# Work-bank assignment of the last output-projection and attention stages, group flags on the PE transposes, and PE and mask ordering in the attention section

A Trainium2 kernel in raw Bass, reviewed for correctness before it was run.

## The reference

~~~python
import numpy as np
import jax
import jax.numpy as jnp
def _softmax(x, axis=-1):
    return jax.nn.softmax(x, axis=axis)
def _gelu(x):
    return jax.nn.gelu(x, approximate=True)
def _silu(x):
    return jax.nn.silu(x)
def _sigmoid(x):
    return jax.nn.sigmoid(x)
def _layernorm(x, axis=-1, eps=1e-05):
    m = jnp.mean(x, axis=axis, keepdims=True)
    v = jnp.var(x, axis=axis, keepdims=True)
    return (x - m) / jnp.sqrt(v + eps)
def _scatter_add(tgt, idx, src, axis=0):
    return tgt.at[idx].add(src)
def _segment_sum(src, seg, n):
    return jax.ops.segment_sum(src, seg, n)
kernel_name = 'mk_sandwich_d1_jaxref_r2_b83cda'
def setup_inputs(seed: int=0):
    np.random.seed(seed)
    _w = jnp.asarray
    def _L0_attn_setup():
        import jax, jax.numpy as jnp
        import numpy as np
        B, T, D = (2, 1024, 512)
        H = 16
        DH = D // H
        EPS = 1e-06
        def _feature_map(x):
            return jax.nn.elu(x) + 1.0
        key = jax.random.key(seed)
        ks = jax.random.split(key, 9)
        s = 0.02
        return {'x': jax.random.normal(ks[0], (B, T, D), dtype=jnp.float32), 'Wq': jax.random.normal(ks[1], (D, D), dtype=jnp.float32) * s, 'bq': jnp.zeros((D,), dtype=jnp.float32), 'Wk': jax.random.normal(ks[2], (D, D), dtype=jnp.float32) * s, 'bk': jnp.zeros((D,), dtype=jnp.float32), 'Wv': jax.random.normal(ks[3], (D, D), dtype=jnp.float32) * s, 'bv': jnp.zeros((D,), dtype=jnp.float32), 'Wo': jax.random.normal(ks[4], (D, D), dtype=jnp.float32) * s, 'bo': jnp.zeros((D,), dtype=jnp.float32)}
    _L0_attn_in = _L0_attn_setup()
    def _L0_ffn_setup():
        import jax, jax.numpy as jnp
        import numpy as np
        BLOCK_SIZE = 32
        FP6_E2M3_MAX = 7.5
        def _build_fp6_e2m3_grid():
            vals = set()
            for bits in range(64):
                s = bits >> 5 & 1
                e = bits >> 3 & 3
                m = bits & 7
                v = m / 8.0 if e == 0 else (1.0 + m / 8.0) * 2.0 ** (e - 1)
                vals.add(-v if s else v)
            return np.array(sorted(vals), dtype=np.float32)
        _GRID = jnp.asarray(_build_fp6_e2m3_grid())
        def _nearest_on_grid(x, grid):
            idx = jnp.clip(jnp.searchsorted(grid, x), 0, grid.shape[0] - 1)
            idx_lo = jnp.maximum(idx - 1, 0)
            v_hi = grid[idx]
            v_lo = grid[idx_lo]
            return jnp.where(jnp.abs(x - v_lo) <= jnp.abs(x - v_hi), v_lo, v_hi)
        def _mx_quantize(t, eps=1e-30):
            rows, K = t.shape
            blocks = t.reshape(rows, K // BLOCK_SIZE, BLOCK_SIZE)
            scales = jnp.maximum(jnp.max(jnp.abs(blocks), axis=-1) / FP6_E2M3_MAX, eps)
            q = _nearest_on_grid(blocks / scales[..., None], _GRID)
            return (q, scales)
        key = jax.random.key(seed)
        k1, k2, k3 = jax.random.split(key, 3)
        x = jax.random.normal(k1, (8, 4096, 512), dtype=jnp.float32)
        weight = jax.random.normal(k2, (512, 512), dtype=jnp.float32) * 0.02
        bias = jax.random.normal(k3, (512,), dtype=jnp.float32) * 0.02
        return {'x': x, 'weight': weight, 'bias': bias}
    _L0_ffn_in = _L0_ffn_setup()
    _d = {'L0_attn_x': _L0_attn_in['x'], 'L0_attn_Wq': _L0_attn_in['Wq'], 'L0_attn_bq': _L0_attn_in['bq'], 'L0_attn_Wk': _L0_attn_in['Wk'], 'L0_attn_bk': _L0_attn_in['bk'], 'L0_attn_Wv': _L0_attn_in['Wv'], 'L0_attn_bv': _L0_attn_in['bv'], 'L0_attn_Wo': _L0_attn_in['Wo'], 'L0_attn_bo': _L0_attn_in['bo'], 'L0_ffn_weight': _L0_ffn_in['weight'], 'L0_ffn_bias': _L0_ffn_in['bias']}
    _x0 = _d['L0_attn_x']
    _d['L0_attn_x'] = jax.random.normal(jax.random.fold_in(jax.random.key(seed), 1), (4, 4096, 512), dtype=_x0.dtype)
    del _x0
    return _d
def reference(L0_attn_x, L0_attn_Wq, L0_attn_bq, L0_attn_Wk, L0_attn_bk, L0_attn_Wv, L0_attn_bv, L0_attn_Wo, L0_attn_bo, L0_ffn_weight, L0_ffn_bias):
    def _L0_attn_ref(x, Wq, bq, Wk, bk, Wv, bv, Wo, bo):
        import jax, jax.numpy as jnp
        import numpy as np
        B, T, D = (2, 1024, 512)
        H = 16
        DH = D // H
        EPS = 1e-06
        def _feature_map(x):
            return jax.nn.elu(x) + 1.0
        b, t, d = x.shape
        q = (x @ Wq.T + bq).reshape(b, t, H, DH).transpose(0, 2, 1, 3)
        k = (x @ Wk.T + bk).reshape(b, t, H, DH).transpose(0, 2, 1, 3)
        v = (x @ Wv.T + bv).reshape(b, t, H, DH).transpose(0, 2, 1, 3)
        q = _feature_map(q)
        k = _feature_map(k)
        kv = jnp.einsum('bhtd,bhte->bhtde', k, v)
        kv_cum = jnp.cumsum(kv, axis=2)
        numerator = jnp.einsum('bhtd,bhtde->bhte', q, kv_cum)
        k_cum = jnp.cumsum(k, axis=2)
        denominator = jnp.einsum('bhtd,bhtd->bht', q, k_cum)
        denominator = jnp.maximum(denominator, EPS)[..., None]
        out = numerator / denominator
        out = out.transpose(0, 2, 1, 3).reshape(b, t, d)
        return out @ Wo.T + bo
    def _L0_ffn_ref(x, weight, bias):
        import jax, jax.numpy as jnp
        import numpy as np
        BLOCK_SIZE = 32
        FP6_E2M3_MAX = 7.5
        def _build_fp6_e2m3_grid():
            vals = set()
            for bits in range(64):
                s = bits >> 5 & 1
                e = bits >> 3 & 3
                m = bits & 7
                v = m / 8.0 if e == 0 else (1.0 + m / 8.0) * 2.0 ** (e - 1)
                vals.add(-v if s else v)
            return np.array(sorted(vals), dtype=np.float32)
        _GRID = jnp.asarray(_build_fp6_e2m3_grid())
        def _nearest_on_grid(x, grid):
            idx = jnp.clip(jnp.searchsorted(grid, x), 0, grid.shape[0] - 1)
            idx_lo = jnp.maximum(idx - 1, 0)
            v_hi = grid[idx]
            v_lo = grid[idx_lo]
            return jnp.where(jnp.abs(x - v_lo) <= jnp.abs(x - v_hi), v_lo, v_hi)
        def _mx_quantize(t, eps=1e-30):
            rows, K = t.shape
            blocks = t.reshape(rows, K // BLOCK_SIZE, BLOCK_SIZE)
            scales = jnp.maximum(jnp.max(jnp.abs(blocks), axis=-1) / FP6_E2M3_MAX, eps)
            q = _nearest_on_grid(blocks / scales[..., None], _GRID)
            return (q, scales)
        batch_shape = x.shape[:-1]
        in_features = x.shape[-1]
        x2 = x.astype(jnp.float32).reshape(-1, in_features)
        w2 = weight.astype(jnp.float32)
        xq, xs = _mx_quantize(x2)
        wq, ws = _mx_quantize(w2)
        xd = (xq * xs[..., None]).reshape(x2.shape)
        wd = (wq * ws[..., None]).reshape(w2.shape)
        out = xd @ wd.T + bias
        return out.reshape(*batch_shape, -1)
    x = L0_attn_x
    x = x + _layernorm(_L0_attn_ref(_layernorm(x, axis=-1), L0_attn_Wq, L0_attn_bq, L0_attn_Wk, L0_attn_bk, L0_attn_Wv, L0_attn_bv, L0_attn_Wo, L0_attn_bo), axis=-1)
    x = x + _layernorm(_L0_ffn_ref(_layernorm(x, axis=-1), L0_ffn_weight, L0_ffn_bias), axis=-1)
    return x
_drawn_inputs = setup_inputs
def setup_inputs(seed=0):
    import zlib
    import numpy as np
    out = dict(_drawn_inputs(seed))
    spreads = {'L0_attn_bq': (0.0, 2.0),
     'L0_attn_bk': (0.0, 2.0),
     'L0_attn_bv': (0.0, 0.1),
     'L0_attn_bo': (0.0, 0.1)}
    factors = {'L0_attn_Wq': 22.352, 'L0_attn_Wk': 5.803}
    for name, (base, spread) in spreads.items():
        noise = np.random.default_rng([zlib.crc32(name.encode()), seed]).standard_normal(out[name].shape)
        drawn = base * np.exp(spread * noise) if base else spread * noise
        out[name] = jnp.asarray(drawn.astype(out[name].dtype))
    for name, factor in factors.items():
        out[name] = (out[name] * factor).astype(out[name].dtype)
    return out
~~~

## The kernel before

This version passed the check below.

Parts that the change does not touch are left out, as marked.

~~~python
from contextlib import ExitStack
import concourse.bass as bass
from concourse import mybir
F32 = mybir.dt.float32
F32R = mybir.dt.float32r
FP8 = mybir.dt.float8e4
ALU = mybir.AluOpType
ACT = mybir.ActivationFunctionType
AX_X = mybir.AxisListType.X
P = 128
NSEQ, LEN, D = 4, 4096, 512
HEADS, DH = 16, 32
G = D // P
HPG = P // DH
TILES = LEN // P
ROWS = NSEQ * P
BLOCK = 32
NBLK = D // BLOCK
FP6_MAX = 7.5
MX_EPS = 1e-30
DEN_EPS = 1e-6
LN_EPS = 1e-5
FP8_SHIFT = 64.0
SEG = 4 + P
CARRY = 3
W0, W1, W2 = range(3)
BANK_ORDER = [
    (("o", 3), W0), (("xd", 0), W1), (("f", 0), W2), (("xd", 1), W1), (("f", 1), W0), (("xd", 2), W1),
    (("f", 2), W2), (("xd", 3), W1), (("v", 0), W0), (("den", 0), W2), (("kn", 0), W1), (("f", 3), W0),
    (("v", 1), W1), (("v", 2), W2), (("v", 3), W0), (("x", 0), W1), (("att", 0), W2),
    (("kn", 1), W0), (("o", 0), W1), (("x", 1), W0), (("att", 1), W2),
    (("kn", 2), W1), (("o", 1), W0), (("x", 2), W1), (("att", 2), W2),
    (("kn", 3), W0), (("x", 3), W1), (("o", 2), W0), (("att", 3), W2),
]
BANK_OF = dict(BANK_ORDER)
STAGES = [stage for stage, _ in BANK_ORDER]
def tile_of(stage):
    name, n = stage
    if name in ("xd", "f") or stage == ("o", 3):
        return -1
    return 1 if name == "x" else 0
def count(tile, n, per=4):
    return tile * per + n + 1
def build(nc, x, wq, wk, wv, wo, wf, bq, bk, bv, bo, bf, consts, out):
    ctx = ExitStack()
    with ctx:
        def sb(name, shape, dt=F32):
            return ctx.enter_context(nc.sbuf_tensor(name, shape, dt))
        def ps(name, shape):
            return ctx.enter_context(nc.psum_tensor(name, shape, F32))
        def sem(name):
            return ctx.enter_context(nc.semaphore(name))
        w_hi = {m: sb(f"w{m}_hi", [P, G, D], F32R) for m in "qkvof"}
        w_lo = {m: sb(f"w{m}_lo", [P, G, D], F32R) for m in "qkvof"}
        bias_q = sb("bias_q", [P, G])
        bias_k = sb("bias_k", [P, G])
        minus_bias_q = sb("minus_bias_q", [P, G])
        minus_bias_k = sb("minus_bias_k", [P, G])
        bias_v = sb("bias_v", [P, D])
        bias_o = sb("bias_o", [P, D])
        bias_f = sb("bias_f", [P, D])
        ident = sb("ident", [P, P])
        causal = sb("causal", [P, P])
        den_sel = sb("den_sel", [P, G, DH])
        bc_sel = sb("bc_sel", [P, G, P], F32R)
# ... lines 66 to 73 left out
        KT = sb("KT", [P, G, NSEQ, SEG])
        QT = sb("QT", [P, G, ROWS])
        V = sb("V", [P, NSEQ, D])
# ... lines 77 to 82 left out
        A = sb("A", [P, HPG, G, P])
        S = sb("S", [P, NSEQ, G, DH])
        past_att = sb("past_att", [P, NSEQ, HPG, P])
        oT_hi = sb("oT_hi", [P, G, P], F32R)
        oT_lo = sb("oT_lo", [P, G, P], F32R)
# ... lines 88 to 100 left out
        F_PLACE = [0, 1, 0, 2]
# ... lines 102 to 112 left out
        state_bank = ps("state_bank", [P, NSEQ, G, DH])
        score_bank = [ps(f"score{j}", [P, G, P]) for j in range(HPG)]
        ident_loaded = sem("ident_loaded")
        wf_loaded = sem("wf_loaded")
# ... lines 117 to 193 left out
        STAGE = {"k": V[:], "q": QT[:], "v": past_att[:].rearrange("p b j t -> p b (j t)"),
                 "o": kc[:].rearrange("p g b t -> p (g b t)")[:, 0:G * D].rearrange("p (g d) -> p g d", g=G)}
        W_DRAM = {"k": wk, "q": wq, "v": wv, "o": wo}
        W_ORDER = "kqov"
        N_SMALL = 7
        wf_bank = [work[0], work[1]]
        freed = {"x": (xT_set, 4), "v": (v_set, 4), "kn": (kn_set, 4), "o": (o_biased, 4), "xd": (xdT_set, 4),
                 "f": (f_biased, 4), "att": (oT_set, 4), "den": (den_clamped, 1)}
        def wait_apart(engine, semaphore, value):
            engine.wait_ge(semaphore, value)
            engine.sem_inc(passed, 1)
        def bank(stage):
            return work[BANK_OF[stage]]
        def by_group(flat):
            return flat.rearrange("p (g t) -> p g t", g=G)
        def had_before(stage, here, before):
            at = STAGES.index(stage)
            for back in range(1, at + len(STAGES) + 1):
                turns, other = (at - back) // len(STAGES), STAGES[(at - back) % len(STAGES)]
                if BANK_OF[other] == BANK_OF[stage] and tile_of(other) in (before if turns else here):
                    return other, turns
            return None
        def take(engine, i, stage, here, before):
            found = had_before(stage, here, before)
            if found is None:
                return
# ... lines 220 to 226 left out
        def kcq(ops, g):
            return ops.tensor_tensor(tokens(kc, g), tokens(kc, g), by_seq(QT[:, g, :]), ALU.mult)
        block = ctx.enter_context(nc.Block())
        @block.sync
        def _(sp):
# ... lines 232 to 246 left out
            def turn(i, prev, cur, nxt):
# ... lines 248 to 250 left out
                for b in range(NSEQ):
                    if prev:
                        store(i - 1, b)
                    if cur:
                        load_res(i, b)
            def load(dst, src, signal):
                sp.dma_start(dst, src).then_inc(signal, 16)
            load_x(0, 0)
            load_x(0, 1)
            load(ident[:], consts[:, 0:P], ident_loaded)
            load(STAGE["k"], W_DRAM["k"], w_loaded["k"])
            load(bias_q[:], bq, qk_bias_loaded)
# ... lines 263 to 268 left out
            load(STAGE["v"], W_DRAM["v"], w_loaded["v"])
            load(causal[:], consts[:, P:2 * P], small_loaded)
            load(den_sel[:].rearrange("p g s -> p (g s)"), consts[:, 2 * P:3 * P], small_loaded)
            load(x_res[:, 0, :], consts[:, 3 * P:3 * P + D], small_loaded)
            load(minus_low[:], consts[:, 3 * P + D:3 * P + D + 4], small_loaded)
            for dst, src in ((bias_v, bv), (bias_o, bo), (bias_f, bf)):
                load(dst[:], src.to_broadcast([P, D]), small_loaded)
            turn(0, False, True, True)
            for i in range(1, TILES - 1):
                turn(i, True, True, True)
            turn(TILES - 1, True, True, False)
            turn(TILES, True, False, False)
            for place, s in enumerate(f_place_free):
                sp.wait_ge(s, 16 * (1 + F_PLACE.count(place) * TILES))
        @block.tensor
        def _(pe):
            def product3(dst, st_hi, st_lo, mv_hi, mv_lo):
                for c in range(G):
                    nc.tensor.matmul(dst, st_hi(c), mv_hi(c), start=(c == 0), stop=False)
                    nc.tensor.matmul(dst, st_hi(c), mv_lo(c), start=False, stop=False)
                    last = nc.tensor.matmul(dst, st_lo(c), mv_hi(c), start=False, stop=(c == G - 1))
                return last
            def by_feature(m, g):
                cols = slice(g * P, (g + 1) * P)
                return product3(score_bank[g][:].rearrange("p g t -> p (g t)"),
                                lambda c: w_hi[m][:, c, cols], lambda c: w_lo[m][:, c, cols],
                                lambda c: xT_hi[:, c, :], lambda c: xT_lo[:, c, :])
            def by_row(m, b, hi, lo, cols):
                return product3(bank((m, b))[:], lambda c: hi[:, c, cols], lambda c: lo[:, c, cols],
                                lambda c: w_hi[m][:, c, :], lambda c: w_lo[m][:, c, :])
            def transposes(stage, src):
                for g in range(G):
                    last = nc.tensor.transpose(bank(stage)[:, g * P:(g + 1) * P], src(g), ident[:])
                return last
            def wf_transposes(g):
                if g < 2:
                    pe.wait_ge(wf_quantised, 4)
                else:
                    pe.wait_ge(wf_lo_set, g - 1)
                for c in range(G):
                    last = nc.tensor.transpose(wf_bank[g % 2][:, c * P:(c + 1) * P], A[:, c, g, :], ident[:])
                last.then_inc(wf_tr, 1)
            def weights(i, m):
                if isinstance(i, int) and i == 0:
                    pe.wait_ge(w_lo_set, 1 + W_ORDER.index(m))
            def turn(i, here, before):
                prev, cur, nxt = -1 in here, 0 in here, 1 in here
                first = isinstance(i, int) and i == 0
                def k(g):
                    if cur:
                        if g == 0:
                            pe.wait_ge(xT_set, count(i, 3))
                            weights(i, "k")
                        by_feature("k", g).then_inc(k_mm, 1)
                def q(g):
                    if cur:
                        pe.wait_ge(k_set, count(i, g))
                        weights(i, "q")
                        by_feature("q", g).then_inc(q_mm, 1)
                def v(b):
                    if cur:
                        take(pe, i, ("v", b), here, before)
                        if first and b == 0:
# ... lines 332 to 334 left out
                def denominators():
                    if cur:
# ... lines 337 to 341 left out
                        for g in range(G):
                            for b in range(NSEQ):
                                last = nc.tensor.matmul(bank(("den", 0))[b * DH:(b + 1) * DH, 0:P], den_sel[:, g, :],
                                                        kc[:, g, b, SEG - P:SEG], start=(g == 0), stop=(g == G - 1))
                        last.then_inc(den_mm, 1)
                def spread():
                    if cur:
# ... lines 349 to 351 left out
                        for g in range(G):
                            for b in range(NSEQ):
                                rows = slice(b * DH, (b + 1) * DH)
                                last = nc.tensor.matmul(score_bank[b][:, g, :], bc_sel[rows, g, :], rden[rows, :],
                                                        start=True, stop=True)
                                if g == G - 1:
                                    last.then_inc(bc_mm, 1)
                def scores(b):
                    if cur:
                        if b == 0:
                            pe.wait_ge(past_set, count(i, HPG - 1))
                        cols = slice(b * P, (b + 1) * P)
                        for g in range(G):
                            for j in range(HPG):
                                rows = slice(j * DH, (j + 1) * DH)
                                last = nc.tensor.matmul(score_bank[j][:, g, :], KT[rows, g, b, SEG - P:SEG],
                                                        QT[rows, g, cols], start=True, stop=True)
                                if g == G - 1:
                                    last.then_inc(score_mm, 1)
                def kn(b):
                    if cur:
                        take(pe, i, ("kn", b), here, before)
                        transposes(("kn", b), lambda g: KT[:, g, b, SEG - P:SEG]).then_inc(kn_tr, 1)
                def past_products():
                    if cur:
# ... lines 377 to 381 left out
                        for b in range(NSEQ):
                            for g in range(G):
                                for j in range(HPG):
                                    rows = slice(j * DH, (j + 1) * DH)
                                    last = nc.tensor.matmul(score_bank[j][g * DH:(g + 1) * DH, b, :], S[rows, b, g, :],
                                                            QT[rows, g, b * P:(b + 1) * P], start=True, stop=True)
                        last.then_inc(past_mm, 1)
                def attend(b):
                    if cur:
                        pe.wait_ge(a_set, count(i, b * HPG + HPG - 1, 16))
                        pe.wait_ge(v_set, count(i, b))
                        pe.wait_ge(seeded, count(i, b))
                        att = by_group(bank(("att", b))[:])
                        for j in range(HPG):
                            for g in range(G):
                                feats = slice((g * HPG + j) * DH, (g * HPG + j + 1) * DH)
                                last = nc.tensor.matmul(att[g * DH:(g + 1) * DH, j, :], V[:, b, feats],
                                                        A[:, j, g, :], start=False, stop=True,
                                                        skip_group_check=True)
                        last.then_inc(att_mm, 1)
                def state(b):
                    if cur:
# ... lines 404 to 406 left out
                        for g in range(G):
                            for j in range(HPG):
                                feats = slice((g * HPG + j) * DH, (g * HPG + j + 1) * DH)
                                last = nc.tensor.matmul(state_bank[j * DH:(j + 1) * DH, b, g, :], Kn[:, feats],
                                                        V[:, b, feats], start=False, stop=True,
                                                        skip_group_check=True)
                        last.then_inc(st_mm, 1)
                def x_transposes(b):
                    if nxt:
# ... lines 416 to 439 left out
                f(0)
                k(3)
                xd_transposes(1)
                q(0)
                q(1)
                f(1)
                xd_transposes(2)
                if first:
                    wf_transposes(0)
                    wf_transposes(1)
                q(2)
                q(3)
                if first:
                    wf_transposes(2)
                    wf_transposes(3)
                f(2)
                xd_transposes(3)
                v(0)
                denominators()
                kn(0)
                f(3)
                spread()
                v(1)
                past_products()
                v(2)
                scores(0)
                v(3)
                x_transposes(0)
                attend(0)
                state(0)
                kn(1)
                scores(1)
                if cur:
                    o(i, 0)
                x_transposes(1)
                attend(1)
                state(1)
                kn(2)
                scores(2)
                if cur:
                    o(i, 1)
                x_transposes(2)
                attend(2)
                state(2)
                kn(3)
                scores(3)
                x_transposes(3)
                if cur:
                    o(i, 2)
                attend(3)
                state(3)
            pe.wait_ge(ident_loaded, 16)
            for b in range(NSEQ):
                found = had_before(("x", b), {1}, set())
                if found:
                    pe.wait_ge(xT_set, count(0, found[0][1]))
                pe.wait_ge(xn_set, count(0, b))
                transposes(("x", b), lambda g: xn[:, g * P:(g + 1) * P]).then_inc(x_tr, 1)
            pe.wait_ge(seq_set, 2)
            nc.tensor.matmul(state_bank[:].rearrange("p b g e -> p (b g e)"), rinv[:],
                             in_seq[:].rearrange("p b t -> p (b t)")[:, 0:D], start=True, stop=True)
            turn(0, {0, 1}, {1})
            for i in range(1, TILES - 1):
                turn(i, {-1, 0, 1}, {-1, 0, 1})
            turn(TILES - 1, {-1, 0}, {-1, 0, 1})
            turn(TILES, {-1}, {-1, 0})
        @block.scalar
        def _(act):
            def high(m):
                act.wait_ge(w_loaded[m], 16)
                nc.scalar.copy(w_hi[m][:], STAGE[m]).then_inc(w_hi_set, 1)
            def wf_high(g):
                act.wait_ge(wf_tr, g + 1)
                nc.scalar.copy(w_hi["f"][:, g, :], wf_bank[g % 2][:]).then_inc(wf_hi_set, 1)
            def selectors():
                act.wait_ge(small_loaded, 16 * N_SMALL)
                nc.scalar.copy(bc_sel[:].rearrange("p g c -> p (g c)"), x_res[:, 0, :]).then_inc(sel_set, 1)
            def x_hi(tile, b):
                act.wait_ge(x_tr, count(tile, b))
                nc.scalar.copy(xT_hi[:, :, b * P:(b + 1) * P], by_group(bank(("x", b))[:])).then_inc(xT_hi_set, 1)
            def norm(tile, n, b, dst, src):
                act.wait_ge(rstd_set[n], count(tile, b))
                return nc.scalar.activation(dst, src, ACT.Identity, bias=shift[n][:, b:b + 1],
                                            scale=rs[n][:, b:b + 1])
            def x_norm(tile, b):
# ... lines 525 to 529 left out
            def turn(i, prev, cur, nxt):
                first = isinstance(i, int) and i == 0
                def clamped_exp(m, g, mm, added, clamped, exp_done):
                    minus_bias = {"q": minus_bias_q, "k": minus_bias_k}[m]
                    act.wait_ge(mm, count(i, g))
                    if added is not None:
                        act.wait_ge(*added)
                    y = score_bank[g][:].rearrange("p g t -> p (g t)")
                    nc.scalar.activation(exp_t[:, g % 2, :], y, ACT.Relu, bias=minus_bias[:, g:g + 1],
                                         scale=-1.0).then_inc(clamped, 1)
# ... lines 540 to 555 left out
                def carry(g):
                    if cur:
                        act.wait_ge(scanned, count(i, g))
                        nc.scalar.copy(KT[:, g, :, CARRY], kc[:, g, :, SEG - 1]).then_inc(kc_set, 1)
                def kn(b):
                    if cur:
                        act.wait_ge(kn_tr, count(i, b))
                        if b > 0:
                            act.wait_ge(st_mm, count(i, b - 1))
                        elif not first:
                            act.wait_ge(st_mm, count(i - 1, NSEQ - 1))
                        nc.scalar.copy(Kn[:], bank(("kn", b))[:]).then_inc(kn_set, 1)
                def o_hi(b):
                    if cur:
                        act.wait_ge(att_mm, count(i, b))
                        nc.scalar.copy(oT_hi[:], by_group(bank(("att", b))[:])).then_inc(oT_hi_set, 1)
                def past(j):
                    if cur:
                        act.wait_ge(past_mm, count(i, 0, 1))
                        nc.scalar.copy(past_att[:, :, j, :], score_bank[j][:]).then_inc(past_set, 1)
                def seed(b):
                    if cur:
                        take(act, i, ("att", b), {0}, set())
                        if b == 0:
                            act.wait_ge(past_set, count(i, HPG - 1))
                        nc.scalar.copy(bank(("att", b))[:],
                                       past_att[:, b, :, :].rearrange("p j t -> p (j t)")).then_inc(seeded, 1)
                def state():
# ... lines 584 to 590 left out
                def xd_hi(b):
                    if prev:
                        act.wait_ge(xd_tr, count(i - 1, b))
                        nc.scalar.copy(xdT_hi[b % 2], by_group(bank(("xd", b))[:])).then_inc(xdT_hi_set, 1)
                def f_norm(b):
                    if prev:
# ... lines 597 to 687 left out
        def _(dve):
# ... lines 689 to 697 left out
            def quantise_wf():
# ... lines 699 to 702 left out
                nc.vector.tensor_reduce(w_amax[:], wf_blocks, AX_X, ALU.max,
                                        apply_absolute_value=True).then_inc(wf_quantised, 1)
                dve.wait_ge(wf_quantised, 1)
                ws = xs[:].rearrange("p b n -> p (b n)")
                rws = rxs[:].rearrange("p b n -> p (b n)")
                nc.vector.tensor_scalar(ws, w_amax[:], FP8_SHIFT / FP6_MAX, FP8_SHIFT * MX_EPS,
                                        ALU.mult, ALU.max).then_inc(wf_quantised, 1)
                dve.wait_ge(wf_quantised, 2)
                nc.vector.reciprocal(rws, ws).then_inc(wf_quantised, 1)
                dve.wait_ge(wf_quantised, 3)
                nc.vector.tensor_tensor(w8, wf_blocks, rws.unsqueeze(2).to_broadcast(wide), ALU.mult,
                                        saturate=False).then_inc(w8_set, 1)
                dve.wait_ge(w8_set, 1)
                nc.vector.tensor_tensor(wf_blocks, w8, ws.unsqueeze(2).to_broadcast(wide),
                                        ALU.mult).then_inc(wf_quantised, 1)
            def join(tile, n, b):
                if n == "x" and not (isinstance(tile, int) and tile == 0):
# ... lines 720 to 729 left out
            def x_lo(tile, b):
                dve.wait_ge(xT_hi_set, count(tile, b))
                cols = slice(b * P, (b + 1) * P)
                nc.vector.tensor_tensor(xT_lo[:, :, cols], by_group(bank(("x", b))[:]),
                                        xT_hi[:, :, cols].bitcast(F32), ALU.subtract).then_inc(xT_set, 1)
            def turn(i, prev, cur, nxt):
                first = isinstance(i, int) and i == 0
                def phi(dst, g, bias_plus_1, exp_done, done):
                    dve.wait_ge(exp_done, count(i, g))
                    nc.vector.scalar_tensor_tensor(dst, by_seq(score_bank[g][:].rearrange("p g t -> p (g t)")),
                                                   bias_plus_1[:, g:g + 1], by_seq(exp_t[:, g % 2, :]),
                                                   ALU.add, ALU.max).then_inc(done, 1)
# ... lines 742 to 747 left out
                def scan(g):
                    if cur:
# ... lines 750 to 755 left out
                        nc.vector.tensor_tensor_scan(kc[:, g, :, :].rearrange("p b t -> p (b t)"),
                                                     in_seq[:].rearrange("p b t -> p (b t)"),
                                                     KT[:, g, :, :].rearrange("p b t -> p (b t)"),
                                                     0.0, ALU.mult, ALU.add).then_inc(scanned, 1)
                def product(g):
                    if cur:
                        dve.wait_ge(q_set, count(i, g))
                        dve.wait_ge(kc_set, count(i, g))
                        kcq(nc.vector, g).then_inc(kcq_set[1], 1)
                def v_bias(b):
                    if cur:
                        dve.wait_ge(v_mm, count(i, b))
                        nc.vector.tensor_tensor(V[:, b, :], bank(("v", b))[:], bias_v[:], ALU.add).then_inc(v_set, 1)
                def clamp():
                    if cur:
                        dve.wait_ge(den_mm, count(i, 0, 1))
                        nc.vector.tensor_scalar(den[:], bank(("den", 0))[:, 0:P], DEN_EPS, None,
                                                ALU.max).then_inc(den_clamped, 1)
                def invert():
                    if cur:
                        dve.wait_ge(den_clamped, count(i, 0, 1))
                        nc.vector.reciprocal(rinv[:], den[:]).then_inc(den_inverted, 1)
                        dve.wait_ge(den_inverted, count(i, 0, 1))
                        nc.vector.tensor_copy(rinv_hi[:], rinv[:]).then_inc(rden_hi_set, 1)
                        dve.wait_ge(rden_hi_set, count(i, 0, 1))
                        nc.vector.scalar_tensor_tensor(rden[:], rinv_hi[:].bitcast(F32), minus_low[:, 0:1], rinv[:],
                                                       ALU.mult, ALU.add).then_inc(rden_set, 1)
                def divide(b):
                    if cur:
                        dve.wait_ge(bc_mm, count(i, b))
                        cols = slice(b * P, (b + 1) * P)
                        nc.vector.tensor_tensor(QT[:, :, cols], score_bank[b][:], QT[:, :, cols],
                                                ALU.mult).then_inc(qn_set, 1)
                def mask(b):
                    if cur:
                        for j in range(HPG):
                            dve.wait_ge(score_mm, count(i, b * HPG + j, 16))
                            nc.vector.tensor_tensor(A[:, j, :, :], score_bank[j][:],
                                                    causal[:].unsqueeze(1).to_broadcast([P, G, P]),
                                                    ALU.mult).then_inc(a_set, 1)
                def o_lo(b):
                    if cur:
                        dve.wait_ge(oT_hi_set, count(i, b))
                        nc.vector.tensor_tensor(oT_lo[:], by_group(bank(("att", b))[:]), oT_hi[:].bitcast(F32),
                                                ALU.subtract).then_inc(oT_set, 1)
                def o_bias(tile, b):
                    dve.wait_ge(o_mm, count(tile, b))
                    if b >= 2:
                        dve.wait_ge(q8_set, count(tile, b - 2))
                    nc.vector.tensor_tensor(o_buf[:, b % 2, :], bank(("o", b))[:], bias_o[:],
                                            ALU.add).then_inc(o_biased, 1)
                def o_seen(tile, b):
                    dve.wait_ge(o_biased, count(tile, b))
                    nc.vector.bn_stats(bn["o"][:, b, :], o_buf[:, b % 2, :]).then_inc(seen["o"], 1)
                def r_seen(tile, b):
                    dve.wait_ge(r_set, count(tile, b))
                    nc.vector.bn_stats(bn["r"][:, b, :], x_res[:, b, :]).then_inc(seen["r"], 1)
                def blocks(b):
                    return o_buf[:, b % 2, :].rearrange("p (n k) -> p n k", k=BLOCK)
                def greatest(tile, b):
                    dve.wait_ge(r_normed, count(tile, b))
                    nc.vector.tensor_reduce(amax[:, b, :], blocks(b), AX_X, ALU.max,
                                            apply_absolute_value=True).then_inc(amax_set, 1)
                def scale(tile, b):
                    dve.wait_ge(amax_set, count(tile, b))
                    nc.vector.tensor_scalar(xs[:, b, :], amax[:, b, :], FP8_SHIFT / FP6_MAX, FP8_SHIFT * MX_EPS,
                                            ALU.mult, ALU.max).then_inc(xs_set, 1)
                    dve.wait_ge(xs_set, count(tile, b))
                    nc.vector.reciprocal(rxs[:, b, :], xs[:, b, :]).then_inc(rxs_set, 1)
                def quantise(tile, b):
                    wait_apart(dve, rxs_set, count(tile, b))
                    nc.vector.tensor_tensor(q8[:, b, :].rearrange("p (n k) -> p n k", k=BLOCK), blocks(b),
                                            rxs[:, b, :].unsqueeze(2).to_broadcast([P, NBLK, BLOCK]),
                                            ALU.mult, saturate=False).then_inc(q8_set, 1)
                def xd_lo(b):
                    if prev:
                        dve.wait_ge(xdT_hi_set, count(i - 1, b))
                        nc.vector.tensor_tensor(xdT_lo[b % 2], by_group(bank(("xd", b))[:]),
                                                xdT_hi[b % 2].bitcast(F32), ALU.subtract).then_inc(xdT_set, 1)
                def f_bias(b):
                    if prev:
                        dve.wait_ge(f_mm, count(i - 1, b))
                        if b < 3:
                            stores = (i - 1) * F_PLACE.count(F_PLACE[b]) + b // 2
                            dve.wait_ge(f_place_free[F_PLACE[b]], 16 * (1 + stores))
                        nc.vector.tensor_tensor(f_out[b], bank(("f", b))[:], bias_f[:], ALU.add).then_inc(f_biased, 1)
                def f_seen(b):
                    if prev:
# ... lines 844 to 919 left out
                product(3)
                xd_lo(3)
                if first:
                    dve.wait_ge(small_loaded, 16 * N_SMALL)
                f_bias(2)
                v_bias(0)
                if prev:
                    widen(i - 1, "f", 1)
                f_seen(2)
                clamp()
                if prev:
                    join(i - 1, "f", 2)
                invert()
                divide(0)
                divide(1)
                divide(2)
                divide(3)
                if nxt:
                    join(i + 1, "x", 1)
                f_bias(3)
                v_bias(1)
                f_seen(3)
                if nxt:
                    x_seen(i + 1, 2)
                    widen(i + 1, "x", 1)
                    join(i + 1, "x", 2)
                    x_seen(i + 1, 3)
                if prev:
                    widen(i - 1, "f", 2)
                v_bias(2)
                mask(0)
                v_bias(3)
                if prev:
                    join(i - 1, "f", 3)
                    widen(i - 1, "f", 3)
                if nxt:
                    x_lo(i + 1, 0)
                o_lo(0)
                if nxt:
                    join(i + 1, "x", 3)
                    widen(i + 1, "x", 2)
                mask(1)
                if cur:
                    o_bias(i, 0)
                    o_seen(i, 0)
                if nxt:
                    x_lo(i + 1, 1)
                if cur:
                    join(i, "o", 0)
                o_lo(1)
                if cur:
                    widen(i, "o", 0)
                if nxt:
                    widen(i + 1, "x", 3)
                mask(2)
                if cur:
                    o_bias(i, 1)
                    r_seen(i, 0)
                    o_seen(i, 1)
                if nxt:
                    x_lo(i + 1, 2)
                o_lo(2)
                if cur:
                    join(i, "r", 0)
                    widen(i, "r", 0)
                mask(3)
                if cur:
                    join(i, "o", 1)
                if nxt:
                    x_lo(i + 1, 3)
                if cur:
                    widen(i, "o", 1)
                    greatest(i, 0)
                    scale(i, 0)
                    quantise(i, 0)
                o_lo(3)
                if cur:
                    o_bias(i, 2)
                    r_seen(i, 1)
                    join(i, "r", 1)
                    widen(i, "r", 1)
                    o_seen(i, 2)
                    join(i, "o", 2)
                    widen(i, "o", 2)
            for b in range(NSEQ):
                x_seen(0, b)
                join(0, "x", b)
                widen(0, "x", b)
            x_lo(0, 0)
            x_lo(0, 1)
            dve.wait_ge(qk_bias_loaded, 16 * 2)
            nc.vector.tensor_scalar(bias_q_plus_1[:], bias_q[:], 1.0, None, ALU.add)
            nc.vector.tensor_scalar(bias_k_plus_1[:], bias_k[:], 1.0, None, ALU.add)
            nc.vector.tensor_scalar(minus_bias_q[:], bias_q[:], -1.0, None, ALU.mult)
            nc.vector.tensor_scalar(minus_bias_k[:], bias_k[:], -1.0, None, ALU.mult).then_inc(minus_set, 1)
            low("k")
            x_lo(0, 2)
            x_lo(0, 3)
            turn(0, False, True, True)
            for i in range(1, TILES - 1):
                turn(i, True, True, True)
            turn(TILES - 1, True, True, False)
            turn(TILES, True, False, False)
        @block.gpsimd
        def _(pool):
            def rstd(tile, n, b):
# ... lines 1026 to 1029 left out
                nc.gpsimd.tensor_scalar(shift[n][:, b:b + 1], mv[n][:, b, 0:1], rs[n][:, b:b + 1], -1.0,
                                        ALU.mult, ALU.mult).then_inc(rstd_set[n], 1)
            def turn(i, prev, cur, nxt):
                def residual(tile, b):
# ... lines 1034 to 1037 left out
                def dequantise(tile, b):
# ... lines 1039 to 1043 left out
                    nc.gpsimd.tensor_tensor(xd[:].rearrange("p (n k) -> p n k", k=BLOCK),
                                            q8[:, b, :].rearrange("p (n k) -> p n k", k=BLOCK),
                                            xs[:, b, :].unsqueeze(2).to_broadcast([P, NBLK, BLOCK]),
                                            ALU.mult).then_inc(xd_set, 1)
                def product(g):
                    if cur:
# ... lines 1050 to 1127 left out
def kernel(L0_attn_x, L0_attn_Wq, L0_attn_bq, L0_attn_Wk, L0_attn_bk, L0_attn_Wv, L0_attn_bv,
# ... lines 1129 to 1150 left out
    args = [nc.dram_tensor(f"in_{n}", a.shape, F32, kind="ExternalInput").ap() for n, a in arrays.items()]
    out = nc.dram_tensor("out", (NSEQ, LEN, D), F32, kind="ExternalOutput").ap()
# ... lines 1153 to 1156 left out
~~~

## The change

The change shortens the chain at the end of each tile. The last attention block moves to bank W0, so its seed no longer waits for the previous block's `o_lo`. `("o", 2)` moves to W2, which frees it from `kn(3)` and frees the next turn's `("o", 3)` from `o_biased`. The four transposes of a stage become one start/stop group, so the whole bank is left marked as written and `attend(3)` can accumulate onto its seed. Scores are issued before the K transposes so that masking starts sooner, and `mask` is split per score bank so that it can be scheduled more finely.

~~~diff
--- before.py
+++ after.py
@@ -29,9 +29,9 @@
     (("f", 2), W2), (("xd", 3), W1), (("v", 0), W0), (("den", 0), W2), (("kn", 0), W1), (("f", 3), W0),
     (("v", 1), W1), (("v", 2), W2), (("v", 3), W0), (("x", 0), W1), (("att", 0), W2),
     (("kn", 1), W0), (("o", 0), W1), (("x", 1), W0), (("att", 1), W2),
     (("kn", 2), W1), (("o", 1), W0), (("x", 2), W1), (("att", 2), W2),
-    (("kn", 3), W0), (("x", 3), W1), (("o", 2), W0), (("att", 3), W2),
+    (("kn", 3), W0), (("x", 3), W1), (("o", 2), W2), (("att", 3), W0),
 ]
 BANK_OF = dict(BANK_ORDER)
 STAGES = [stage for stage, _ in BANK_ORDER]
 def tile_of(stage):
@@ -297,9 +297,10 @@
                 return product3(bank((m, b))[:], lambda c: hi[:, c, cols], lambda c: lo[:, c, cols],
                                 lambda c: w_hi[m][:, c, :], lambda c: w_lo[m][:, c, :])
             def transposes(stage, src):
                 for g in range(G):
-                    last = nc.tensor.transpose(bank(stage)[:, g * P:(g + 1) * P], src(g), ident[:])
+                    last = nc.tensor.matmul(bank(stage)[:, g * P:(g + 1) * P], src(g), ident[:], start=(g == 0),
+                                            stop=(g == G - 1), is_transpose=True, skip_group_check=True)
                 return last
             def wf_transposes(g):
                 if g < 2:
                     pe.wait_ge(wf_quantised, 4)
@@ -466,24 +467,24 @@
                 v(3)
                 x_transposes(0)
                 attend(0)
                 state(0)
+                scores(1)
                 kn(1)
-                scores(1)
                 if cur:
                     o(i, 0)
                 x_transposes(1)
                 attend(1)
                 state(1)
+                scores(2)
                 kn(2)
-                scores(2)
                 if cur:
                     o(i, 1)
                 x_transposes(2)
                 attend(2)
                 state(2)
+                scores(3)
                 kn(3)
-                scores(3)
                 x_transposes(3)
                 if cur:
                     o(i, 2)
                 attend(3)
@@ -785,15 +786,14 @@
                         dve.wait_ge(bc_mm, count(i, b))
                         cols = slice(b * P, (b + 1) * P)
                         nc.vector.tensor_tensor(QT[:, :, cols], score_bank[b][:], QT[:, :, cols],
                                                 ALU.mult).then_inc(qn_set, 1)
-                def mask(b):
-                    if cur:
-                        for j in range(HPG):
-                            dve.wait_ge(score_mm, count(i, b * HPG + j, 16))
-                            nc.vector.tensor_tensor(A[:, j, :, :], score_bank[j][:],
-                                                    causal[:].unsqueeze(1).to_broadcast([P, G, P]),
-                                                    ALU.mult).then_inc(a_set, 1)
+                def mask(b, j):
+                    if cur:
+                        dve.wait_ge(score_mm, count(i, b * HPG + j, 16))
+                        nc.vector.tensor_tensor(A[:, j, :, :], score_bank[j][:],
+                                                causal[:].unsqueeze(1).to_broadcast([P, G, P]),
+                                                ALU.mult).then_inc(a_set, 1)
                 def o_lo(b):
                     if cur:
                         dve.wait_ge(oT_hi_set, count(i, b))
                         nc.vector.tensor_tensor(oT_lo[:], by_group(bank(("att", b))[:]), oT_hi[:].bitcast(F32),
@@ -946,9 +946,12 @@
                     x_seen(i + 1, 3)
                 if prev:
                     widen(i - 1, "f", 2)
                 v_bias(2)
-                mask(0)
+                mask(0, 0)
+                mask(0, 1)
+                mask(0, 2)
+                mask(0, 3)
                 v_bias(3)
                 if prev:
                     join(i - 1, "f", 3)
                     widen(i - 1, "f", 3)
@@ -957,9 +960,12 @@
                 o_lo(0)
                 if nxt:
                     join(i + 1, "x", 3)
                     widen(i + 1, "x", 2)
-                mask(1)
+                mask(1, 0)
+                mask(1, 1)
+                mask(1, 2)
+                mask(1, 3)
                 if cur:
                     o_bias(i, 0)
                     o_seen(i, 0)
                 if nxt:
@@ -970,9 +976,12 @@
                 if cur:
                     widen(i, "o", 0)
                 if nxt:
                     widen(i + 1, "x", 3)
-                mask(2)
+                mask(2, 0)
+                mask(2, 1)
+                mask(2, 2)
+                mask(2, 3)
                 if cur:
                     o_bias(i, 1)
                     r_seen(i, 0)
                     o_seen(i, 1)
@@ -981,9 +990,12 @@
                 o_lo(2)
                 if cur:
                     join(i, "r", 0)
                     widen(i, "r", 0)
-                mask(3)
+                mask(3, 0)
+                mask(3, 1)
+                mask(3, 2)
+                mask(3, 3)
                 if cur:
                     join(i, "o", 1)
                 if nxt:
                     x_lo(i + 1, 3)
~~~

## The check

The check is the build for the chip, then a run in the instruction-level simulator with its race detector on. The run must end, and the outputs must be finite and agree with the reference within bounds. The ways it can end:

A. it passes
B. a data race: two accesses to the same memory (SBUF, PSUM or DRAM) that nothing orders, a PSUM bank conflict among them
C. a semaphore race: a wait that different increments can meet, or an increment or clear that is not ordered with a wait and can change what the wait sees
D. deadlock or hang: instructions wait on each other for ever, whether the build finds the cycle, the simulator stops, or the run times out
E. NaN or inf turns up in an output or on the way
F. wrong values: finite, but they differ from the reference by more than the check allows
G. a read of memory that was never written or still holds another tile's data, or an access out of bounds
H. the build refuses the kernel: no space, an operand or instruction that the hardware rules do not allow, or a check of the builder such as low-precision accumulation
I. the chip stops the program with an error

## The review, before the run

**Written bits under `attend(3)`.** This is the riskiest dependence. `attend` uses `start=False` over a seed that ScalarE copied in, so every column's bit must already be set. The Trainium skill's PSUM page says ScalarE writes leave the bits alone, and that a start clears them over the whole bank.

- W0 now runs `kn3` then `att3`. Four separately started transposes would leave only the last 128 columns marked, and three quarters of the seed would be overwritten.
- The new `start=(g == 0)` clears once. Groups 1 to 3 find clear bits, overwrite and set them, so all 512 columns are marked. The same page records that an fp32 transpose sets its bits, and the output and `ident` are F32.
- No PE write enters W0 between `kn(3)` and `attend(3)`, because `o(i, 2)` is now in W2.
- `att0` to `att2` still follow `v2` in W2. Its `product3` marks the whole bank.

**Bank hand-overs, from `had_before`.**
- `att3` (W0): the previous user is `kn3`, so ScalarE waits `kn_set` to 4i+4. `here={0}` does not hide a closer user, since `x3` is in W1 and `o2` in W2.
- `o2` (W2): the previous user is `att2`, freed by `oT_set` at 4i+3. That is also its own operand's signal.
- `o3` of the next turn (W0): the previous user is `att3`, so it needs `oT_set` at 4(i-1)+4. `o_lo` waits for `oT_hi_set`, so both bank readers are covered.
- `f0` (W2): the previous user is `o2`, freed by `o_biased`. `o_bias(i, 2)` is the bank's only reader and runs at the end of the DVE turn.
- `kn3` still waits for `o1`'s `o_biased`, and `f1` for `o3`'s.
- First turn: `before={1}` excludes `att3`, so `v0` still finds `x1`. Last turns: `before` contains 0, so `att3` and `o2` are found.

**Orderings lost with the old waits.** ScalarE no longer waits `oT_set` in `seed(3)`. `o_hi(3)` overwrites `oT_hi`, but it waits `att_mm`. On PE, `attend(3)` follows `o(i, 2)`, which has consumed `oT_hi` and waited for `o_lo(2)`. PE no longer waits `kn_set` in `o(2)`. `state(3)` is covered all the same: `attend(3)` before it on PE waits for `seeded`, which `seed(3)` raises after its own wait for `kn_set`.

**Scores before `kn`.** `scores(b)` for b>0 has no wait. It is protected because `attend(b-1)` earlier on PE waits for all four masks through `a_set`. `A` is rewritten only after `score_mm(b)`, which follows `attend(b-1)` on PE. `kn` and `scores` only read KT, and the increments per semaphore are unchanged.

**Deadlock.**
- `kn1` needs `v_set(3)`, which comes after `mask(0, 3)`.
- `kn2` needs `o_biased(0)`, which comes after `mask(1, 3)`. Its scores were issued earlier.
- `kn3` needs `o_biased(1)`, which comes after `mask(2, 3)`.
- None of these closes a cycle, since the moved `scores` waits on nothing.
- The new self-dependence is ScalarE waiting for its own `kn_set` in `seed(3)`. It hangs only if `seed(3)` precedes `kn(3)` in the ScalarE order, which is not shown. The old `seed(3)` had to wait for `o_lo(2)`, while `kn(3)` needed only `state(2)` and an earlier DVE bias. `kn(3)` first is therefore the natural order.

**Masks.** `mask(b, 0..3)` is called in the old order with the same threshold `count(i, b * HPG + j, 16)`. `a_set` still gains 16 per turn.

**Operands of the transpose.** The data is stationary and identity is moving, which gives in.T @ I, as the skill's TensorE page describes. `skip_group_check=True` covers the later column ranges. The last call stops the group and carries the returned increment.

**Least trust:** the ScalarE order of `kn(3)` against `seed(3)`, then the simulator's bit handling for `is_transpose` with `start=False`.

Chances: A 70%, B 6%, C 3%, D 9%, E 1%, F 6%, G 1%, H 4%, I 0%.

Forecast: A

## The result

The version passed the check. It also gave the right result on a Trainium2 chip.

## An earlier try

An earlier version of this change gave wrong values:

~~~text
output 0 (4, 4096, 512): relative error 1.149e-01 (under 2e-2 is asked for); farthest at (3, 2572, 499): 1.7306430339813232 for 0.19603848457336426
~~~

From that version to this one:

~~~diff
--- before.py
+++ after.py
@@ -292,19 +292,20 @@
                 cols = slice(g * P, (g + 1) * P)
                 return product3(score_bank[g][:].rearrange("p g t -> p (g t)"),
                                 lambda c: w_hi[m][:, c, cols], lambda c: w_lo[m][:, c, cols],
                                 lambda c: xT_hi[:, c, :], lambda c: xT_lo[:, c, :])
             def by_row(m, b, hi, lo, cols):
                 return product3(bank((m, b))[:], lambda c: hi[:, c, cols], lambda c: lo[:, c, cols],
                                 lambda c: w_hi[m][:, c, :], lambda c: w_lo[m][:, c, :])
             def transposes(stage, src):
                 for g in range(G):
-                    last = nc.tensor.transpose(bank(stage)[:, g * P:(g + 1) * P], src(g), ident[:])
+                    last = nc.tensor.matmul(bank(stage)[:, g * P:(g + 1) * P], src(g), ident[:], start=(g == 0),
+                                            stop=(g == G - 1), is_transpose=True, skip_group_check=True)
                 return last
             def wf_transposes(g):
                 if g < 2:
                     pe.wait_ge(wf_quantised, 4)
                 else:
                     pe.wait_ge(wf_lo_set, g - 1)
                 for c in range(G):
                     last = nc.tensor.transpose(wf_bank[g % 2][:, c * P:(c + 1) * P], A[:, c, g, :], ident[:])
                 last.then_inc(wf_tr, 1)
~~~

## Which parts matter

Each of these was run through the same check:

- the change without its part at lines 33 to 33 (from `(("kn", 3), W0), (("x", 3), W1), (("o", 2), W0), (("att", 3), W2),`) of the kernel before: passed the check
- the change without its part at lines 301 to 471 (from `last = nc.tensor.transpose(bank(stage)[:, g * P:(g + 1) * P], src(g), `) of the kernel before: gave wrong values ("output 0 (4, 4096, 512): relative error 1.149e-01 (under 2e-2 is asked for); farthest at (3, 2572, 499): 1.7306430339813232 for 0.19603848457336426")

## Why

**The written bits under `attend(3)`.** This place is decided by runs. `attend` accumulates with `start=False, stop=True` onto a seed that ScalarE wrote with `nc.scalar.copy(bank(("att", b))[:], ...)`. The Trainium skill's page "PSUM — Partial Sum Buffer" says that ScalarE writes leave the written bits alone. It also says that a start clears the bits of the whole bank in the quadrants it writes, and that a matmul without start overwrites where the bit is clear.

The new map puts `(("att", 3), W0)` directly after `(("kn", 3), W0)` in that bank, because `("o", 2)` has gone to W2. The last PE writes to W0 before `attend(3)` are therefore the four transposes of `kn(3)`.

If each transpose starts its own group, each clears the marks of the one before. Only columns 384 to 511 stay marked, which are `att[:, 3, :]`. For `j` = 0, 1, 2 the matmul then replaces the seed, and the past contribution of 12 of the 16 heads is lost for sequence 3.

The earlier try had the new map and the old `nc.tensor.transpose` line. It gave relative error 1.149e-01, farthest at (3, 2572, 499). Index 3 is the sequence that `attend(3)` serves. Token 2572 lies in tile 20, where there is a past to lose.

The cure is `start=(g == 0)`. Group 0 clears the bank once. Groups 1 to 3 find clear bits, overwrite and mark. All 512 columns are marked when `attend(3)` arrives, so it adds to the seed.

**Both parts together.** With line 33 put back to its old map, the check passes. The grouped flags are thus harmless for all users of `transposes` shown, and the old map did not need them: there every `att` stage sits in W2, where `v(2)`'s `product3` marks all 512 columns first. With the part at lines 301 to 471 removed, the new map fails with exactly the error of the earlier try. By its line numbers that part also holds the move of `scores(1)` before `kn(1)`; the moves of `scores(2)` and `scores(3)` lie beyond line 471. The earlier try had the move of `scores(1)` and the part-less version did not, yet the error agrees to every printed digit, so that move did not change the reported error.

**Bank hand-overs.** `take` derives each wait from `BANK_ORDER` through `had_before`, so moving two entries moves the waits with them. `att3` now follows `kn3` and needs `kn_set`. `o2` follows `att2` and needs `oT_set`. The next `o3` follows `att3`, and the next `f0` follows `o2` and needs `o_biased`. A wait written by hand for the old map could have gone stale here (not run).

**Scores before `kn`.** PE runs `attend(b-1)` before `scores(b)`, and that waits with `pe.wait_ge(a_set, count(i, b * HPG + HPG - 1, 16))`. At b-1 = 0 the threshold is 16i + 4, when all four masks have read the score banks. The masks of block b wait for `score_mm`, raised after `attend(b-1)` has read `A`. Moving `scores(b)` above `attend(b-1)` would lose this cover (not run).

**Masks.** `mask(b, j)` is called in the old order with the old threshold, and `a_set` still rises by 16 per turn.

**Not settled.** The default start flag of `nc.tensor.transpose` is not printed; the failing runs fit one start per call. No run removed the mask split alone, or `skip_group_check=True`. The ScalarE order of `kn(3)` before `seed(3)` lies in omitted lines; the run ended, so it caused no hang.

## On a chip

The simulator follows written bits by its own model, so its pass alone leaves open whether the chip marks and clears them as assumed for an fp32 transpose without start. The Trainium skill's PSUM page reports that an fp32 transpose sets its bits on silicon, and this version also gave the right result on a Trainium2 chip, which closes the question for this kernel.

## The review in hindsight

The forecast was right. The deciding step was under the written bits: "Four separately started transposes would leave only the last 128 columns marked, and three quarters of the seed would be overwritten." The earlier try and the run without the part at lines 301 to 471 both showed wrong values of that kind. The review tied the new `start=(g == 0)` to the new place of `att3` after `kn3`, which is why it did not take the flag change for a cosmetic one. It also noted that `att0` to `att2` still follow `v2`, which explains why only sequence 3 was at risk.

A step that rested on likelihood rather than on a line was: "`kn(3)` first is therefore the natural order." The ScalarE order was not visible; the review named it among the points of least trust and gave deadlock 9% in all. The run ended, so the reading held.

## What to carry to other kernels

When a bank map changes in a kernel that accumulates with `start=False` onto data seeded by ScalarE or VectorE, find the last start in that bank and its quadrants before the accumulation and count which columns it and the later PE writes leave marked. Several starts in the same bank and quadrants leave marked only what the last start and later writes covered, so a bank that was safe after a full-width product is not safe after four separately started transposes. The semaphores can be complete and the race detector quiet while the numbers are wrong. With fp32 transposes that together cover the bank, one start on the first and none on the rest marks every column. This does not carry over to bf16- or fp8-output transposes, which the PSUM page reports as not setting the bits of their own outputs.
